# A change to a kernel

A Trainium2 kernel in Tile for eight cores. Each change is traced through the code before it is run; then its result is given, and at the end why.

## The inputs

From the reference program:

~~~python
kernel_name = 'mk_early_fusion_d1_tok_img1024_r4_37cdb2'
~~~

The reference program's inputs, by name, type and shape, before any split over the cores:

~~~text
x: bfloat16 [4, 5, 128, 128]
txt: bfloat16 [4, 512, 256]
L0_tok_W: bfloat16 [320, 256]
L0_tok_gamma: bfloat16 [256]
L0_attn_norm_w: bfloat16 [256]
L0_attn_Wq: bfloat16 [256, 1024]
L0_attn_Wkv: bfloat16 [256, 2048]
L0_attn_Wout: bfloat16 [1024, 256]
L0_attn_Wg: bfloat16 [256, 16]
L0_ffn_gate_w: bfloat16 [256, 8]
L0_ffn_w1: bfloat16 [8, 256, 1024]
L0_ffn_w2: bfloat16 [8, 1024, 256]
~~~

## The kernel

This version passes the check below.

~~~python
from contextlib import ExitStack
import concourse.bass as bass
import concourse.tile as tile
from concourse import mybir
from concourse.libnrt import PhysicalAddress, logical_to_physical_core_id
from concourse.masks import make_identity
from concourse.replica_groups import get_dma_mask_from_physical
BF = mybir.dt.bfloat16
FH = mybir.dt.float16
F32 = mybir.dt.float32
ACTF = mybir.ActivationFunctionType
ALU = mybir.AluOpType
AX = mybir.AxisListType
PSUM = bass.MemoryType.PSUM
ORDERED = {mybir.EngineType.PE, mybir.EngineType.DVE, mybir.EngineType.Activation}
POOL = mybir.EngineType.Pool
SP = mybir.EngineType.SP
P = 128
NT = 6
NCORES = 8
SLOTS = 192
EPS = 1e-5
RMS_EPS = 1.1920928955078125e-07
CHUNKS = ((0, 2), (2, 4), (4, 6))
SHIFT, SAFE_MIN, SAFE_MAX = 18.0, 1e-30, 1e30
SCORE = 100.0
def input_shard_spec():
    b = ("core_a", "core_b")
    return {
        "x": (b, None, None, None),
        "txt": (b, None, None),
        "L0_attn_Wq": (None, "hbm"),
        "L0_attn_Wout": ("hbm", None),
        "L0_attn_Wg": (None, "hbm"),
        "L0_ffn_w1": ("hbm", None, None),
        "L0_ffn_w2": ("hbm", None, None),
    }
def on_act(e, j):
    return j < NT - 2 or (e != 3 if j == NT - 2 else e % 2 == 0)
def in_turn(*steps):
    steps = list(steps)
    while steps:
        for step in list(steps):
            try:
                next(step)
            except StopIteration:
                steps.remove(step)
def rank_of(arm):
    return arm.logical % NCORES
def route(arm, rank):
    logical = arm.logical - arm.logical % NCORES + rank
    phys = logical_to_physical_core_id(logical, arm.node_id_4, trn_type="TRN2")
    pa = PhysicalAddress.from_phys(phys, node_id=arm.node_id_4)
    return pa.pnc, pa.rid, get_dma_mask_from_physical(int(arm) % 128, phys)
def kernel(tc: tile.TileContext, ins: dict, outs: list) -> None:
    with ExitStack() as est:
        Kernel(tc, ins, outs[0], est).run()
class Kernel:
    def __init__(self, tc, ins, out, est):
        self.tc, self.nc, self.ins, self.out, self.est = tc, tc.nc, ins, out, est
        self.cp = est.enter_context(tc.tile_pool(name="const", bufs=1))
        self.wp = est.enter_context(tc.tile_pool(name="work", bufs=3))
        self.groups = [list(range(NCORES))]
    def run(self):
        tc, cp = self.tc, self.cp
        self.recv = cp.tile([P, NT, 256], FH, name="recv")
        self.recv2 = cp.tile([P, NT, 256], FH, name="recv2")
        self.fin = cp.tile([P, 4, NT, 256], BF, name="fin")
        self.flags = cp.tile([P, NCORES, 16], F32, name="flags")
        self.nc.vector.memset(self.recv2[:].rearrange("p j c -> p (j c)").bitcast(F32), 0.0)
        shared = [self.recv[:], self.recv2[:], self.fin[:], self.flags[:]]
        self.true_max = False
        with tc.collective(replica_groups=self.groups, shared_outs=shared, sems=NT + 2 * len(CHUNKS) + 1) as cc:
            self.cc = cc
            self.loads()
            self.consts()
            self.layer()
        unsafe = self.nc.values_load(self.flag[0:1, 0:1], min_val=0, max_val=1)
        with tc.If(unsafe > 0):
            self.again()
    def again(self):
        tc, nc, cp = self.tc, self.nc, self.cp
        self.true_max = True
        self.unlimit = cp.tile([P, 1], F32, name="unlimit")
        nc.vector.reciprocal(out=self.unlimit[:], in_=self.limit[:])
        nc.vector.tensor_scalar(out=self.unlimit[:], in0=self.unlimit[:], scalar1=0.125, scalar2=None, op0=ALU.mult)
        self.headsel = cp.tile([8, 8, P], BF, name="headsel")
        nc.gpsimd.memset(self.headsel[:], 1.0)
        nc.gpsimd.affine_select(
            out=self.headsel[:], in_=self.headsel[:], compare_op=ALU.is_equal, fill=0.0, base=0,
            pattern=[[-1, 8], [0, P]], channel_multiplier=1,
        )
        shared = [self.recv[:], self.recv2[:], self.fin[:]]
        with tc.collective(replica_groups=self.groups, shared_outs=shared, sems=NT + 2 * len(CHUNKS)) as cc:
            self.cc = cc
            self.layer()
    def layer(self):
        tc = self.tc
        with tc.tile_pool(name="ps_a", bufs=4, space=PSUM) as sp, tc.tile_pool(
            name="ps_m", bufs=2, space=PSUM
        ) as mp, tc.tile_pool(name="ps_g", bufs=2, space=PSUM) as gp, tc.tile_pool(name="pt", bufs=22) as ptp:
            self.sp, self.mp, self.gp, self.ptp = sp, mp, gp, ptp
            if not self.true_max:
                self.alloc()
            with tc.manual_schedule(engines=ORDERED):
                self.stages()
        with tc.tile_pool(name="ep", bufs=1, reuse_waits="tile") as ep:
            self.moe(ep)
    def stages(self):
        fast = not self.true_max
        groups = [(i, g) for i in range(NT) for g in range(i + 1)]
        slots = [[] for _ in range(len(groups) + 12)]
        for i in range(NT):
            first, last = i * (i + 1) // 2, i * (i + 1) // 2 + i
            for slot, step, args in (
                (first + (i + 2) // 2, self.values, (i, 0)),
                (last + 1, self.values, (i, 1)),
                (last + 3, self.turn_values, (i,)),
                (last + 4, self.project, (i,)),
                (last + 8, self.residual, (i,)),
                (last + 9, self.turn_residual, (i,)),
                (last + 10, self.gate, (i,)),
                (last + 11, self.keys, (i,)),
                (last + 13, self.turn_keys, (i,)),
                (last + 14, self.keep_keys, (i,)),
            ):
                if slot < len(groups) - 1:
                    slots[slot].append((step, args))
        self.blk = [{} for _ in range(NT)]
        self.kept = {}
        if fast:
            self.tokens()
        else:
            self.scores(*groups[0])
            self.scores(*groups[1])
        for n in range(len(groups)):
            if n + 2 < len(groups):
                self.scores(*groups[n + 2])
            in_turn(*(step(*args) for step, args in slots[n]))
            if fast and n == 4:
                self.late_consts()
        l = NT - 1
        cmp = [self.compare(j) for j in range(NT)]
        in_turn(self.values(l, 1), self.keys(l - 2))
        in_turn(self.turn_keys(l - 2), cmp[0])
        in_turn(self.turn_values(l), self.keep_keys(l - 2), self.residual(l - 1))
        in_turn(self.project(l), self.turn_residual(l - 1), cmp[1])
        in_turn(self.gate(l - 1), self.count(0))
        in_turn(cmp[2], self.keys(l - 1))
        in_turn(self.turn_keys(l - 1), self.count(1))
        in_turn(self.keep_keys(l - 1), cmp[3])
        in_turn(self.residual(l), self.count(2))
        in_turn(self.turn_residual(l), *(self.normal(i) for i in range(l - 1)))
        next(cmp[4])
        in_turn(self.gate(l), self.count(3))
        next(cmp[4])
        in_turn(self.keys(l))
        in_turn(self.turn_keys(l), cmp[4])
        in_turn(self.keep_keys(l))
        in_turn(cmp[5], self.count(l - 1), self.normal(l - 1))
        if fast:
            self.send_check()
        in_turn(self.count(l), self.normal(l))
    def limiter(self):
        nc, cp, wp = self.nc, self.cp, self.wp
        ps = self.mp.tile([P, 2], F32, name="misc")
        nc.tensor.matmul(ps[:], lhsT=self.onesf[:], rhs=self.squares[:], start=True, stop=True)
        tot = wp.tile([P, 2], F32, name="tot")
        nc.vector.tensor_copy(out=tot[:], in_=ps[:])
        prod = wp.tile([P, 1], F32, name="prod")
        nc.vector.tensor_scalar(
            out=prod[:], in0=tot[:, 0:1], scalar1=tot[:, 1:2], scalar2=1e-30, op0=ALU.mult, op1=ALU.add
        )
        nc.gpsimd.tensor_tensor(out=prod[:], in0=prod[:], in1=self.mhalf[:, 0:1], op=ALU.pow)
        self.limit = cp.tile([P, 1], F32, name="limit")
        nc.vector.tensor_scalar(
            out=self.limit[:], in0=prod[:], scalar1=32.0 * SCORE, scalar2=1.0, op0=ALU.mult, op1=ALU.min
        )
    def send_check(self):
        nc, wp, cc = self.nc, self.wp, self.cc
        l = self.lall[:].rearrange("p i h -> p (i h)")
        ok = wp.tile([P, 2, NT * 8], F32, name="ok")
        nc.vector.tensor_scalar(out=ok[:, 0], in0=l, scalar1=1.0 / SAFE_MAX, scalar2=None, op0=ALU.is_ge)
        nc.vector.scalar_tensor_tensor(
            out=ok[:, 1], in0=l, scalar=1.0 / SAFE_MIN, in1=ok[:, 0], op0=ALU.is_le, op1=ALU.mult
        )
        mine = wp.tile([P, 16], F32, name="mine")
        nc.vector.memset(mine[:], 0.0)
        nc.vector.tensor_reduce(out=mine[:, 0:1], in_=ok[:, 1], axis=AX.X, op=ALU.min)
        nc.vector.scalar_tensor_tensor(
            out=mine[:, 0:1], in0=self.limit[:], scalar=1.0, in1=mine[:, 0:1], op0=ALU.is_ge, op1=ALU.mult
        )
        cc.remote_dma_broadcast_einops(
            self.flags[:], mine[:], remote_sem=cc.sems[NT + 2 * len(CHUNKS)], repeat="R p f -> S p R f"
        )
    def read_check(self, pool):
        nc, cp, wp, cc = self.nc, self.cp, self.wp, self.cc
        cc.wait_inc(cc.sems[NT + 2 * len(CHUNKS)], 16, acquire=[self.flags[:]])
        ok = wp.tile([P, 1], BF, name="okall")
        nc.vector.tensor_reduce(out=ok[:], in_=self.flags[:, :, 0], axis=AX.X, op=ALU.min)
        ps = pool.tile([1, 1], F32, name="pg")
        nc.tensor.matmul(ps[:], lhsT=ok[:], rhs=self.ones[:, 0:1], start=True, stop=True)
        self.flag = cp.tile([1, 1], mybir.dt.int32, name="flag")
        nc.vector.tensor_scalar(out=self.flag[:], in0=ps[:], scalar1=P - 0.5, scalar2=None, op0=ALU.is_lt)
    def minus_max(self, i):
        nc, wp, tok, nb = self.nc, self.wp, slice(i * P, (i + 1) * P), i + 1
        neg = wp.tile([P, 8], BF, name="neg")
        for h in range(8):
            m, r = h // 2, slice(64 * (h % 2), 64 * (h % 2) + 64)
            mx = wp.tile([P, 3], F32, name="rowmax")
            nc.vector.memset(mx[:], -3.0e38)
            for c in range(0, i, 4):
                n = min(4, i - c) * P
                ps = self.sp.tile([P, 512], F32, name="sps")
                nc.tensor.matmul(
                    ps[:, 0:n], lhsT=self.qT[r, m, tok], rhs=self.kT[r, m, c * P : c * P + n], start=True, stop=True
                )
                nc.vector.tensor_reduce(out=mx[:, c // 4 : c // 4 + 1], in_=ps[:, 0:n], axis=AX.X, op=ALU.max)
            ps = self.sp.tile([P, P], F32, name="sps")
            nc.tensor.matmul(ps[:], lhsT=self.qT[r, m, tok], rhs=self.kT[r, m, tok], start=True, stop=True)
            own = wp.tile([P, P], F32, name="diag")
            nc.vector.tensor_copy(out=own[:], in_=ps[:])
            nc.gpsimd.affine_select(
                out=own[:], in_=own[:], compare_op=ALU.is_ge, fill=-3.0e38, base=0, pattern=[[-1, P]],
                channel_multiplier=1,
            )
            nc.vector.tensor_reduce(out=mx[:, 2:3], in_=own[:], axis=AX.X, op=ALU.max)
            nc.vector.tensor_reduce(out=neg[:, h : h + 1], in_=mx[:], axis=AX.X, op=ALU.max, negate=True)
        ps = self.mp.tile([8, P], BF, name="misc")
        nc.tensor.transpose(ps[:], neg[:], self.identb[:])
        rows = wp.tile([8, P], BF, name="negT")
        nc.vector.tensor_copy(out=rows[:], in_=ps[:])
        return rows
    def loads(self):
        nc, ins, cp = self.nc, self.ins, self.cp
        x = ins["x"]
        self.x3 = x3 = cp.tile([40, 2048], BF, name="x3")
        def image(c, eng):
            eng.dma_start(
                out=x3[c * 8 : (c + 1) * 8, :].rearrange("p (i w) -> p i w", i=16),
                in_=x[0, c].rearrange("(i p) w -> p i w", p=8),
            )
        self.txt_sb = cp.tile([P, 4, 256], BF, name="txt_sb")
        nc.gpsimd.dma_start(out=self.txt_sb[:], in_=ins["txt"][0].rearrange("(j p) d -> p j d", p=P))
        self.tokw = cp.tile([40, 8, 256], BF, name="tokw")
        nw = cp.tile([P, 2], BF, name="nw")
        self.gamma = cp.tile([P, 256], BF, name="gamma")
        wq = cp.tile([P, 2, 512], BF, name="wq")
        wk = cp.tile([P, 2, 512], BF, name="wk")
        wv = cp.tile([P, 2, 512], BF, name="wv")
        wg = cp.tile([P, 2, 8], BF, name="wg")
        wkv = ins["L0_attn_Wkv"].rearrange("(k p) d -> p k d", p=P)
        nc.scalar.dma_start(out=self.tokw[:], in_=ins["L0_tok_W"].rearrange("(k q) d -> k q d", q=8))
        for c in range(5):
            image(c, (nc.sync, nc.scalar)[c % 2])
        nc.sync.dma_start(out=nw[:], in_=ins["L0_attn_norm_w"].rearrange("(k p) -> p k", p=P))
        nc.sync.dma_start(out=wq[:], in_=ins["L0_attn_Wq"].rearrange("(k p) d -> p k d", p=P))
        para = nc.scalar.partition_id() % 2
        nc.scalar.dma_start(out=wk[:], in_=wkv[:, :, bass.ds(para * 512, 512)])
        nc.sync.dma_start(
            out=self.gamma[:], in_=ins["L0_tok_gamma"][:].unsqueeze(0).broadcast_to([P, 256])
        )
        nc.scalar.dma_start(out=wv[:], in_=wkv[:, :, bass.ds(para * 512 + 1024, 512)])
        par = nc.sync.partition_id() % 2
        nc.gpsimd.dma_start(out=wg[:], in_=ins["L0_attn_Wg"].rearrange("(k p) d -> p k d", p=P))
        self.warm = cp.tile([P, 1], F32, name="warm0")
        nc.vector.memset(self.warm[:], 0.0)
        self.nw, self.nwf = nw, cp.tile([P, 2], F32, name="nwf")
        self.raw = {"q": wq, "k": wk, "v": wv, "g": wg}
        self.w16 = {n: cp.tile([P, 2, 8 if n == "g" else 512], FH, name="w16" + n) for n in "qkvg"}
        self.squares = cp.tile([P, 2], F32, name="squares")
        self.wo = cp.tile([P, 4, 256], BF, name="wo")
        nc.sync.dma_start(out=self.wo[:], in_=ins["L0_attn_Wout"].rearrange("(k p) d -> p k d", p=P))
        self.gw = cp.tile([P, 2, 8], BF, name="gw")
        gwv = ins["L0_ffn_gate_w"].rearrange("(k p) d -> p k d", p=P)
        nc.sync.dma_start(out=self.gw[:, :, 0:4], in_=gwv[:, :, bass.ds(par * 4, 4)])
        nc.sync.dma_start(out=self.gw[:, :, 4:8], in_=gwv[:, :, bass.ds(4 - par * 4, 4)])
        self.w1 = cp.tile([P, 4, 2, 1024], BF, name="w1")
        self.w2 = cp.tile([P, 4, 8, 256], BF, name="w2")
        for e in range(4):
            nc.sync.dma_start(out=self.w1[:, e], in_=ins["L0_ffn_w1"][e].rearrange("(k p) h -> p k h", p=P))
            nc.sync.dma_start(out=self.w2[:, e], in_=ins["L0_ffn_w2"][e].rearrange("(k p) c -> p k c", p=P))
    def fold(self, name):
        nc = self.nc
        src, dst = self.raw[name], self.w16[name]
        for k in range(2):
            w = self.nwf[:, k : k + 1]
            if name in "qv":
                nc.scalar.activation(out=dst[:, k], in_=src[:, k], func=ACTF.Copy, scale=w)
            else:
                eng = nc.vector if name == "k" else nc.gpsimd
                eng.tensor_scalar(out=dst[:, k], in0=src[:, k], scalar1=w, scalar2=None, op0=ALU.mult)
    def square(self, name):
        sq, n = self.wp.tile([P, 2, 256], FH, name="sq"), "qk".index(name)
        self.nc.scalar.activation(
            out=sq[:], in_=self.w16[name][:, :, ::2], func=ACTF.Square, accum_out=self.squares[:, n : n + 1]
        )
    def consts(self):
        nc, cp = self.nc, self.cp
        self.mhalf = cp.tile([P, 4], F32, name="mhalf")
        nc.gpsimd.memset(self.mhalf[:], -0.5)
        self.onesf = cp.tile([P, P], F32, name="onesf")
        nc.gpsimd.memset(self.onesf[:], 1.0)
        self.ident = cp.tile([P, P], FH, name="ident")
        make_identity(nc, self.ident[:])
        self.vv = cp.tile([P, NT, 8, 65], FH, name="vv")
        nc.gpsimd.memset(self.vv[:, :, :, 64:65], 2.0)
        self.kk = cp.tile([P, NT, 2, 4, 32], FH, name="kk")
        nc.vector.memset(self.kk[:], 1.0)
        nc.gpsimd.memset(self.kk[:, :, 1, :, 2:4], -1.0)
        self.kT2 = cp.tile([P, 2, NT * P], FH, name="kT2")
        tie = cp.tile([P, 2, 4, 32], BF, name="tie")
        nc.gpsimd.memset(tie[:], 2.0**-16)
        pidx = cp.tile([P, 4], F32, name="pidx")
        nc.gpsimd.iota(pidx[:], [[0, 4]], base=0, channel_multiplier=1, allow_small_or_imprecise_dtypes=True)
        for n, sign in ((0, 1.0), (1, -1.0)):
            nc.gpsimd.tensor_scalar(
                out=tie[:, n, :, n], in0=pidx[:], scalar1=sign * 2.0**-16, scalar2=None, op0=ALU.mult
            )
        self.tie = tie
        self.tieT = cp.tile([P, 2, P], BF, name="tieT")
        self.mean256 = cp.tile([P, P], BF, name="mean256")
        nc.gpsimd.memset(self.mean256[:], 1.0 / 256)
        self.identb = cp.tile([P, P], BF, name="identb")
        make_identity(nc, self.identb[:])
        self.iota = cp.tile([P, SLOTS], BF, name="iota")
        nc.gpsimd.iota(
            self.iota[:], [[1, SLOTS]], base=0, channel_multiplier=0, allow_small_or_imprecise_dtypes=True
        )
        self.alpha = cp.tile([P, NT, 4], F32, name="alpha")
        self.beta = cp.tile([P, NT, 4], F32, name="beta")
        nc.gpsimd.memset(self.alpha[:], 0.5)
        for j in range(NT):
            rows = [
                (64.0 * (j + 1) if on_act(e, j) else 0.0) - 1.0
                + sum(64 if on_act(e, k) else 128 for k in range(j + 1, NT))
                for e in range(4)
            ]
            for e in range(4):
                if not on_act(e, j):
                    nc.gpsimd.memset(self.alpha[:, j, e : e + 1], 1.0)
            for v in sorted(set(rows)):
                where = [e for e in range(4) if rows[e] == v]
                step = where[1] - where[0] if len(where) > 1 else 1
                if where == list(range(where[0], where[-1] + 1, step)):
                    nc.gpsimd.memset(self.beta[:, j, where[0] : where[-1] + 1 : step], v)
                else:
                    for e in where:
                        nc.gpsimd.memset(self.beta[:, j, e : e + 1], v)
        self.ones = cp.tile([P, 2], BF, name="ones")
        nc.gpsimd.memset(self.ones[:, 0:1], 1.0)
        nc.gpsimd.memset(self.ones[:, 1:2], 0.5)
    def norm_stats(self, srcs, name, bias, scale):
        nc, wp, n = self.nc, self.wp, len(srcs)
        mv = wp.tile([P, n, 2], F32, name=name + "_mv")
        st = wp.tile([P, n, 6], F32, name=name + "_st")
        for k, src in enumerate(srcs):
            nc.vector.bn_stats(out=st[:, k], in_=src)
        for k in range(n):
            nc.vector.bn_aggr(out=mv[:, k], in_=st[:, k])
        ve = wp.tile([P, n], F32, name=name + "_ve")
        nc.vector.tensor_scalar(out=ve[:], in0=mv[:, :, 1], scalar1=scale, scalar2=bias, op0=ALU.mult, op1=ALU.add)
        rs = wp.tile([P, n], F32, name=name + "_rs")
        nc.gpsimd.tensor_tensor(out=rs[:], in0=ve[:], in1=self.mhalf[:, 0:n], op=ALU.pow)
        return [(mv[:, k, 0:1], rs[:, k : k + 1]) for k in range(n)]
    def mean_var(self, src, name, mv=None):
        nc, wp = self.nc, self.wp
        st = wp.tile([P, 6], F32, name=name + "_st")
        nc.vector.bn_stats(out=st[:], in_=src)
        if mv is None:
            mv = wp.tile([P, 2], F32, name=name + "_mv")[:]
        nc.vector.bn_aggr(out=mv, in_=st[:])
        return mv
    def normalize(self, out, src, mean, rstd):
        self.nc.vector.tensor_scalar(
            out=out, in0=src, scalar1=mean, scalar2=rstd, op0=ALU.subtract, op1=ALU.mult
        )
    def transpose2(self, dst, src, pool, name):
        nc = self.nc
        tp = pool.tile([P, 2, P], FH, name=name)
        for k in range(2):
            nc.tensor.transpose(tp[:, k], src[:, k * P : (k + 1) * P], self.ident[:])
        nc.vector.tensor_copy(out=dst, in_=tp[:])
    def tokens(self):
        nc, cp = self.nc, self.cp
        h0i = cp.tile([P, 2, 256], F32, name="h0i")
        self.h0 = [h0i[:, 0], h0i[:, 1]] + [self.txt_sb[:, j] for j in range(4)]
        x3v = self.x3[:].rearrange("k (n q) -> k n q", q=8)
        hps, T = [], range(2, NT)
        for j in range(2):
            hp = self.sp.tile([P, 256], F32, name="sps")
            for q in range(8):
                nc.tensor.matmul(
                    hp[:], lhsT=x3v[:, j * P : (j + 1) * P, q], rhs=self.tokw[:, q], start=q == 0, stop=q == 7
                )
            hps.append(hp)
        nc.scalar.activation(out=self.warm[:], in_=self.warm[:], func=ACTF.Exp)
        nc.scalar.copy(out=self.nwf[:], in_=self.nw[:])
        stats = self.norm_stats([self.h0[j] for j in T], "ln1", RMS_EPS * EPS, 1.0 + RMS_EPS)
        self.fold("q")
        self.square("q")
        mv0 = self.image_mean(hps[0])
        xn = [self.centred(self.h0[j], *stats[j - 2]) for j in (2, 3)]
        self.fold("k")
        self.square("k")
        self.fold("v")
        self.fold("g")
        st0 = self.image_stats(*mv0)
        self.turn(2, xn[0])
        mv1 = self.image_mean(hps[1])
        self.turn(3, xn[1])
        self.limiter()
        self.qkv(2)
        x0 = self.centred(mv0[1][:], *st0[:2])
        xn += [self.centred(self.h0[j], *stats[j - 2]) for j in (4, 5)]
        self.turn(0, x0)
        st1 = self.image_stats(*mv1)
        self.qkv(3)
        self.turn(4, xn[2])
        self.qkv(0)
        x1 = self.centred(mv1[1][:], *st1[:2])
        self.turn(5, xn[3])
        self.scores(0, 0)
        self.qkv(4)
        self.turn(1, x1)
        self.qkv(5)
        self.qkv(1)
        self.scores(1, 0)
        for j, (mv, st) in enumerate(((mv0, st0), (mv1, st1))):
            nc.gpsimd.tensor_scalar(out=h0i[:, j], in0=mv[1][:], scalar1=st[2], scalar2=None, op0=ALU.mult)
    def late_consts(self):
        nc, cp = self.nc, self.cp
        gps = self.mp.tile([P, 8], F32, name="misc")
        for k in range(2):
            nc.tensor.matmul(gps[:], lhsT=self.mean256[:], rhs=self.gw[:, k], start=k == 0, stop=k == 1)
        self.gwc = cp.tile([P, 2, 8], FH, name="gwc")
        for k in range(2):
            nc.vector.tensor_tensor(out=self.gwc[:, k], in0=self.gw[:, k], in1=gps[:], op=ALU.subtract)
        tp = self.mp.tile([P, 2, P], BF, name="misc")
        for n in range(2):
            nc.tensor.transpose(tp[:, n], self.tie[:, n].rearrange("p e c -> p (e c)"), self.identb[:])
        nc.vector.tensor_copy(out=self.tieT[:], in_=tp[:])
    def image_mean(self, hp):
        nc, wp = self.nc, self.wp
        mv = self.mean_var(hp[:], "tok")
        u = wp.tile([P, 256], F32, name="u")
        nc.vector.scalar_tensor_tensor(
            out=u[:], in0=hp[:], scalar=mv[:, 0:1], in1=self.gamma[:], op0=ALU.subtract, op1=ALU.mult
        )
        ve = wp.tile([P, 2], F32, name="tok_ve")
        nc.vector.tensor_scalar(out=ve[:, 0:1], in0=mv[:, 1:2], scalar1=EPS, scalar2=None, op0=ALU.add)
        t = wp.tile([P, 1], F32, name="tok_t")
        nc.vector.tensor_scalar(
            out=t[:], in0=mv[:, 1:2], scalar1=RMS_EPS * EPS, scalar2=RMS_EPS * EPS * EPS, op0=ALU.mult, op1=ALU.add
        )
        return t, u, ve
    def image_stats(self, t, u, ve):
        nc, wp = self.nc, self.wp
        mu = self.mean_var(u[:], "tokg")
        nc.vector.scalar_tensor_tensor(
            out=ve[:, 1:2], in0=mu[:, 1:2], scalar=1.0 + RMS_EPS, in1=t[:], op0=ALU.mult, op1=ALU.add
        )
        rs = wp.tile([P, 2], F32, name="tok_rs")
        nc.gpsimd.tensor_tensor(out=rs[:], in0=ve[:], in1=self.mhalf[:, 0:2], op=ALU.pow)
        return mu[:, 0:1], rs[:, 1:2], rs[:, 0:1]
    def centred(self, src, mean, rs):
        xn = self.wp.tile([P, 256], FH, name="xn", bufs=4)
        self.normalize(xn[:], src, mean, rs)
        return xn
    def turn(self, j, xn):
        self.transpose2(self.xT[:, :, j * P : (j + 1) * P], xn, self.mp, "misc")
    def alloc(self):
        cp = self.cp
        self.xT = cp.tile([P, 2, NT * P], FH, name="xT")
        self.qT = cp.tile([P, 4, NT * P], FH, name="qT")
        self.kT = cp.tile([P, 4, NT * P], FH, name="kT")
        self.gtanh = cp.tile([P, NT, 8], F32, name="gtanh")
        self.lall = cp.tile([P, NT, 8], F32, name="lall")
        self.own = cp.tile([P, NT, 256], FH, name="own")
        self.hn = cp.tile([P, NT, 256], FH, name="hn")
        self.h1 = cp.tile([P, NT, 256], FH, name="h1")
        self.rank = cp.tile([P, 4, NT], F32, name="rank")
    def qkv(self, i):
        nc, tok = self.nc, slice(i * P, (i + 1) * P)
        for name, dst in (("q", self.qT), ("k", self.kT)):
            ps = self.sp.tile([P, 4, P], F32, name="sps")
            w = self.w16[name]
            for m in range(4):
                for k in range(2):
                    nc.tensor.matmul(
                        ps[:, m], lhsT=w[:, k, m * P : (m + 1) * P], rhs=self.xT[:, k, tok], start=k == 0, stop=k == 1
                    )
            if name == "q":
                nc.scalar.mul(out=dst[:, :, tok], in_=ps[:], mul=self.limit[:])
            else:
                nc.vector.tensor_copy(out=dst[:, :, tok], in_=ps[:])
        ps = self.sp.tile([P, 512], F32, name="sps")
        for k in range(2):
            nc.tensor.matmul(ps[:], lhsT=self.xT[:, k, tok], rhs=self.w16["v"][:, k], start=k == 0, stop=k == 1)
        copy = nc.vector.tensor_copy if i < 2 else nc.scalar.copy
        copy(out=self.vv[:, i, :, 0:64], in_=ps[:].rearrange("p (h d) -> p h d", h=8))
        gp = self.mp.tile([P, 8], F32, name="misc")
        for k in range(2):
            nc.tensor.matmul(gp[:], lhsT=self.xT[:, k, tok], rhs=self.w16["g"][:, k], start=k == 0, stop=k == 1)
        nc.scalar.activation(out=self.gtanh[:, i], in_=gp[:], func=ACTF.Tanh, scale=0.5)
    def scores(self, i, g):
        nc, nb = self.nc, i + 1
        if g == 0:
            self.rows = self.minus_max(i) if self.true_max else None
        rows = self.rows
        shift, scale = (0.0, self.unlimit[:]) if self.true_max else (-SHIFT, 0.125)
        sps = [self.sp.tile([P, 4, P], F32, name="sps") for _ in range(2)]
        diag = []
        for s in range(4):
            m, j = divmod(4 * g + s, nb)
            if j == i:
                diag.append(s)
            for hh in range(2):
                r = slice(64 * hh, 64 * hh + 64)
                nc.tensor.matmul(
                    sps[hh][:, s], lhsT=self.kT[r, m, j * P : (j + 1) * P], rhs=self.qT[r, m, i * P : (i + 1) * P],
                    start=True, stop=rows is None,
                )
                if rows is not None:
                    nc.tensor.matmul(
                        sps[hh][:, s], lhsT=self.headsel[:, 2 * m + hh], rhs=rows[:], start=False, stop=True
                    )
        for hh in range(2):
            pt = self.ptp.tile([P, 4, P], BF, name="pt")
            nc.scalar.activation(out=pt[:], in_=sps[hh][:], func=ACTF.Exp, scale=scale, bias=shift)
            if diag:
                step = diag[1] - diag[0] if len(diag) > 1 else 1
                v = pt[:, diag[0] : diag[-1] + 1 : step]
                nc.gpsimd.affine_select(
                    out=v, in_=v, compare_op=ALU.is_ge, fill=0.0, base=0,
                    pattern=[[0, len(diag)], [1, P]], channel_multiplier=-1,
                )
            for s in range(4):
                m, j = divmod(4 * g + s, nb)
                self.blk[i][2 * m + hh, j] = pt[:, s]
    def values(self, i, half):
        nc, wp, blk, b0 = self.nc, self.wp, self.blk[i], 4 * half
        if half == 0:
            self.kept["osb", i] = wp.tile([P, 8, 64], FH, name="osb")
        osb = self.kept["osb", i]
        ops = self.mp.tile([P, 4, 65], F32, name="misc")
        for hh in range(4):
            for j in range(i + 1):
                nc.tensor.matmul(
                    ops[:, hh], lhsT=blk[b0 + hh, j], rhs=self.vv[:, j, b0 + hh], start=j == 0, stop=j == i
                )
        yield
        rl = self.lall[:, i, b0 : b0 + 4]
        nc.vector.reciprocal(out=rl, in_=ops[:, :, 64])
        yield
        sc = wp.tile([P, 4], F32, name="sc")
        nc.vector.scalar_tensor_tensor(
            out=sc[:], in0=self.gtanh[:, i, b0 : b0 + 4], scalar=1.0, in1=rl, op0=ALU.add, op1=ALU.mult
        )
        yield
        nc.vector.tensor_tensor(
            out=osb[:, b0 : b0 + 4], in0=ops[:, :, 0:64], in1=sc[:].unsqueeze(2).broadcast_to([P, 4, 64]),
            op=ALU.mult,
        )
    def turn_values(self, i):
        nc = self.nc
        tps = self.mp.tile([P, 4, P], FH, name="misc")
        of = self.kept.pop(("osb", i))[:].rearrange("p h d -> p (h d)")
        for k in range(4):
            nc.tensor.transpose(tps[:, k], of[:, k * P : (k + 1) * P], self.ident[:])
        yield
        oT = self.kept["oT", i] = self.wp.tile([P, 4, P], FH, name="oT")
        nc.vector.tensor_copy(out=oT[:], in_=tps[:])
    def project(self, i):
        nc, cc, oT = self.nc, self.cc, self.kept.pop(("oT", i))
        wps = self.mp.tile([P, 256], F32, name="misc")
        for k in range(4):
            nc.tensor.matmul(wps[:], lhsT=oT[:, k], rhs=self.wo[:, k], start=k == 0, stop=k == 3)
        yield
        nc.vector.scalar_tensor_tensor(
            out=self.own[:, i], in0=self.h0[i], scalar=0.5, in1=wps[:], op0=ALU.mult, op1=ALU.add
        )
        for arm in self.tc.SwitchCoreId([POOL]):
            pid, rid, mask = route(arm, rank_of(arm) ^ 1)
            cc.remote_dma(
                self.recv[:, i], self.own[:, i], remote_sem=cc.sems[i], pid=pid, routing_id=rid, dma_engine_mask=mask
            )
    def residual(self, i):
        nc, wp, cc = self.nc, self.wp, self.cc
        cc.wait_inc(cc.sems[i], 16, acquire=[self.recv[:, i]])
        h1 = self.h1[:, i]
        nc.vector.tensor_tensor(out=h1, in0=self.own[:, i], in1=self.recv[:, i], op=ALU.add)
        yield
        st = wp.tile([P, 6], F32, name="ln2_st")
        nc.vector.bn_stats(out=st[:], in_=h1)
        yield
        mv = wp.tile([P, 2], F32, name="ln2_mv", bufs=NT)
        nc.vector.bn_aggr(out=mv[:], in_=st[:])
        yield
        ve = wp.tile([P, 1], F32, name="ln2_ve")
        nc.vector.tensor_scalar(out=ve[:], in0=mv[:, 1:2], scalar1=EPS, scalar2=None, op0=ALU.add)
        rs = wp.tile([P, 1], F32, name="ln2_rs", bufs=NT)
        nc.gpsimd.tensor_tensor(out=rs[:], in0=ve[:], in1=self.mhalf[:, 0:1], op=ALU.pow)
        self.kept["ln2", i] = mv[:, 0:1], rs[:]
    def turn_residual(self, i):
        nc = self.nc
        tp = self.gp.tile([P, 2, P], FH, name="post")
        for k in range(2):
            nc.tensor.transpose(tp[:, k], self.h1[:, i, k * P : (k + 1) * P], self.ident[:])
        yield
        hT = self.kept["hT", i] = self.wp.tile([P, 2, P], FH, name="hT")
        nc.vector.tensor_copy(out=hT[:], in_=tp[:])
    def gate(self, i):
        nc, wp = self.nc, self.wp
        hT, rs = self.kept.pop(("hT", i)), self.kept["ln2", i][1]
        gp = self.gp.tile([P, 8], F32, name="post")
        for k in range(2):
            nc.tensor.matmul(gp[:], lhsT=hT[:, k], rhs=self.gwc[:, k], start=k == 0, stop=k == 1)
        yield
        mx = wp.tile([P, 1], F32, name="mx")
        nc.vector.tensor_reduce(out=mx[:], in_=gp[:], axis=AX.X, op=ALU.max, negate=True)
        yield
        nb = wp.tile([P, 1], F32, name="nb")
        nc.vector.tensor_tensor(out=nb[:], in0=mx[:], in1=rs, op=ALU.mult)
        ex = wp.tile([P, 8], F32, name="ex")
        se = wp.tile([P, 1], F32, name="se")
        nc.scalar.activation(out=ex[:], in_=gp[:], func=ACTF.Exp, scale=rs, bias=nb[:], accum_out=se[:])
        self.kept["ex", i] = ex, se
    def keys(self, i):
        nc, wp = self.nc, self.wp
        ex, se = self.kept.pop(("ex", i))
        rse = wp.tile([P, 1], F32, name="rse")
        nc.vector.reciprocal(out=rse[:], in_=se[:])
        yield
        flat = self.kk[:, i].rearrange("p n e c -> p (n e c)")
        hi, lo = (flat[:, c : c + 252].rearrange("p (n r) -> p n r", n=2)[:, :, 0:97:32] for c in (2, 3))
        full = wp.tile([P, 4], F32, name="full")
        for dst, src in ((hi, ex[:, 0:4].unsqueeze(1).broadcast_to([P, 2, 4])), (full[:], ex[:, 0:4])):
            nc.vector.tensor_scalar(
                out=dst, in0=src, scalar1=rse[:], scalar2=2.0**14, op0=ALU.mult, op1=ALU.mult
            )
        yield
        nc.vector.tensor_tensor(
            out=lo, in0=full[:].unsqueeze(1).broadcast_to([P, 2, 4]), in1=hi, op=ALU.subtract
        )
    def turn_keys(self, i):
        nc = self.nc
        tp = self.kept["keys", i] = self.gp.tile([P, 2, P], FH, name="post")
        for n in range(2):
            nc.tensor.transpose(tp[:, n], self.kk[:, i, n].rearrange("p e c -> p (e c)"), self.ident[:])
        yield
    def keep_keys(self, i):
        self.nc.vector.tensor_copy(
            out=self.kT2[:, :, i * P : (i + 1) * P], in_=self.kept.pop(("keys", i))[:]
        )
        yield
    def normal(self, i):
        mean, rs = self.kept.pop(("ln2", i))
        self.normalize(self.hn[:, i], self.h1[:, i], mean, rs)
        yield
    def compare(self, j):
        nc, wp, n = self.nc, self.wp, (j + 1) * P
        pieces = [(c0, min(n, c0 + 512)) for c0 in range(0, n, 512)]
        racc = wp.tile([P, len(pieces), 4], F32, name=f"racc{len(pieces)}")
        G = [wp.tile([P, NT * P], BF, name="G", bufs=8) for _ in range(4)]
        self.kept["G", j] = racc, G
        for e in range(4):
            for x, (c0, c1) in enumerate(pieces):
                rows, trow = slice(32 * e, 32 * e + 4), slice(32 * e, 32 * e + 2)
                w, last = c1 - c0, c1 == n
                dps = self.sp.tile([P, 512], F32, name="sps")
                nc.tensor.matmul(
                    dps[:, 0:w], lhsT=self.kT2[rows, 0, j * P : (j + 1) * P], rhs=self.kT2[rows, 1, c0:c1],
                    start=True, stop=not last, tile_position=(32 * e, 0),
                )
                if last:
                    nc.tensor.matmul(
                        dps[:, w - P : w], lhsT=self.tieT[trow, 0], rhs=self.tieT[trow, 1], start=False, stop=True,
                        tile_position=(32 * e, 0),
                    )
                acc = racc[:, x, e : e + 1]
                if on_act(e, j):
                    nc.scalar.activation(
                        out=G[e][:, c0:c1], in_=dps[:, 0:w], func=ACTF.Sign, bias=2.0**-60, accum_out=acc
                    )
                else:
                    nc.vector.tensor_scalar(
                        out=G[e][:, c0:c1], in0=dps[:, 0:w], scalar1=0.0, scalar2=0.0, op0=ALU.is_ge, op1=ALU.add,
                        accum_out=acc,
                    )
            yield
    def count(self, j):
        nc, wp = self.nc, self.wp
        racc, G = self.kept.pop(("G", j))
        if j:
            cs = self.mp.tile([P, 4, NT], F32, name="misc")
            for e in range(4):
                k = 1 if on_act(e, j) else 0
                for i in range(j):
                    nc.tensor.matmul(
                        cs[:, e, i : i + 1], lhsT=G[e][:, i * P : (i + 1) * P], rhs=self.ones[:, k : k + 1],
                        start=True, stop=True,
                    )
        if j == NT - 1:
            warm = wp.tile([P, 4], F32, name="warm")
            nc.scalar.activation(out=warm[:], in_=racc[:, 1], func=ACTF.Gelu)
        yield
        row = racc[:, 0]
        if racc.shape[1] == 2:
            nc.vector.tensor_tensor(out=row, in0=row, in1=racc[:, 1], op=ALU.add)
        t2 = wp.tile([P, 4], F32, name="t2")
        nc.vector.tensor_tensor(out=t2[:], in0=row, in1=self.alpha[:, j], op=ALU.mult)
        yield
        nc.vector.tensor_tensor(out=self.rank[:, :, j], in0=t2[:], in1=self.beta[:, j], op=ALU.add)
        yield
        if j:
            r = self.rank[:, :, 0:j]
            nc.vector.tensor_tensor(out=r, in0=r, in1=cs[:, :, 0:j], op=ALU.subtract)
    def moe(self, ep):
        nc, tc, rank = self.nc, self.tc, self.rank
        oh = ep.tile([P, NT, 4, SLOTS], FH, name="oh")
        xin = ep.tile([P, 4, 2, SLOTS], FH, name="xin")
        hT = ep.tile([P, 4, 8, SLOTS], FH, name="hTe")
        ohT = ep.tile([P, 6, NT * P], FH, name="ohT")
        y = ep.tile([P, 6, 256], FH, name="y")
        psl = ep.tile([P, 6], F32, name="psl")
        facc = ep.tile([P, NT, 256], F32, name="facc")
        part = ep.tile([P, NT, 256], FH, name="part")
        res = ep.tile([P, NT, 256], BF, name="res")
        for e in range(4):
            for j in range(NT):
                nc.vector.tensor_scalar(
                    out=oh[:, j, e], in0=self.iota[:], scalar1=rank[:, e, j : j + 1], scalar2=None,
                    op0=ALU.is_equal,
                )
        with tc.tile_pool(name="ps_e", bufs=2, space=PSUM) as pp:
            for q in range(2):
                pair = a, b = (2 * q, 2 * q + 1)
                parts = [[(a, 0, 0, P)], [(a, P, 0, 64), (b, 0, 64, 64)], [(b, 64, 0, P)]]
                for e in pair:
                    ps = pp.tile([P, 2, SLOTS], F32, name="pg")
                    for cb in range(2):
                        for j in range(NT):
                            nc.tensor.matmul(
                                ps[:, cb], lhsT=self.hn[:, j, cb * P : (cb + 1) * P], rhs=oh[:, j, e],
                                start=j == 0, stop=j == NT - 1,
                            )
                    nc.vector.tensor_copy(out=xin[:, e], in_=ps[:])
                for e in pair:
                    for m in range(0, 8, 2):
                        ps = pp.tile([P, 2, SLOTS], F32, name="pu")
                        for mm in range(2):
                            for k in range(2):
                                nc.tensor.matmul(
                                    ps[:, mm], lhsT=self.w1[:, e, k, (m + mm) * P : (m + mm + 1) * P],
                                    rhs=xin[:, e, k], start=k == 0, stop=k == 1,
                                )
                        nc.scalar.activation(out=hT[:, e, m : m + 2], in_=ps[:], func=ACTF.Gelu)
                for c, segs in enumerate(parts):
                    c += 3 * q
                    tp = pp.tile([P, NT * P], FH, name="pt2", bufs=1)
                    src = oh[:].rearrange("p j e s -> p j (e s)")[:, :, c * P : (c + 1) * P]
                    for j in range(NT):
                        nc.tensor.transpose(tp[:, j * P : (j + 1) * P], src[:, j], self.ident[:])
                    nc.vector.tensor_copy(out=ohT[:, c], in_=tp[:])
                    pps = pp.tile([P, 1], F32, name="pg")
                    for e, s0, p0, n in segs:
                        for j in range(NT):
                            nc.tensor.matmul(
                                pps[p0 : p0 + n], lhsT=oh[:, j, e, s0 : s0 + n], rhs=self.kk[:, j, 1, e, 0:1],
                                start=j == 0, stop=j == NT - 1,
                            )
                    nc.vector.tensor_scalar(
                        out=psl[:, c : c + 1], in0=pps[:], scalar1=2.0**-14, scalar2=None, op0=ALU.mult
                    )
                for c, segs in enumerate(parts):
                    c += 3 * q
                    ps = pp.tile([P, 256], F32, name="py", bufs=1)
                    for k in range(8):
                        for e, s0, p0, n in segs:
                            nc.tensor.matmul(
                                ps[p0 : p0 + n], lhsT=hT[:, e, k, s0 : s0 + n], rhs=self.w2[:, e, k],
                                start=k == 0, stop=k == 7,
                            )
                    nc.vector.tensor_scalar(
                        out=y[:, c], in0=ps[:], scalar1=psl[:, c : c + 1], scalar2=None, op0=ALU.mult
                    )
                for j in range(NT):
                    ps = pp.tile([P, 256], F32, name="po")
                    for c in range(3 * q, 3 * q + 3):
                        nc.tensor.matmul(
                            ps[:], lhsT=ohT[:, c, j * P : (j + 1) * P], rhs=y[:, c], start=c == 3 * q,
                            stop=c == 3 * q + 2,
                        )
                    if q == 0:
                        nc.vector.scalar_tensor_tensor(
                            out=facc[:, j], in0=self.h1[:, j], scalar=0.5, in1=ps[:], op0=ALU.mult, op1=ALU.add
                        )
                    else:
                        nc.vector.tensor_tensor(out=part[:, j], in0=facc[:, j], in1=ps[:], op=ALU.add)
                    if not (q or j or self.true_max):
                        self.read_check(pp)
                    if q and j + 1 in [c1 for _, c1 in CHUNKS]:
                        self.swap_halves(part, j // 2)
        for c in range(len(CHUNKS)):
            self.to_rank0(part, res, c)
    def swap_halves(self, part, c):
        cc, js = self.cc, slice(*CHUNKS[c])
        for arm in self.tc.SwitchCoreId([POOL]):
            r = rank_of(arm)
            pid, rid, mask = route(arm, r ^ 1)
            theirs = slice(64, 128) if r % 2 == 0 else slice(0, 64)
            cc.remote_dma(
                self.recv2[theirs, js], part[theirs, js], remote_sem=cc.sems[NT + c], pid=pid, routing_id=rid,
                dma_engine_mask=mask,
            )
    def to_rank0(self, part, res, c):
        nc, cc, fin, js = self.nc, self.cc, self.fin, slice(*CHUNKS[c])
        cc.wait_inc(cc.sems[NT + c], 16, acquire=[self.recv2[:, js]])
        nc.vector.tensor_tensor(out=res[:, js], in0=part[:, js], in1=self.recv2[:, js], op=ALU.add)
        sem = cc.sems[NT + len(CHUNKS) + c]
        outv = self.out.rearrange("b (j p) d -> p b j d", p=P)
        for arm in self.tc.SwitchCoreId([POOL, SP]):
            r = rank_of(arm)
            if r != 0:
                pid, rid, mask = route(arm, 0)
                mine = slice(64, 128) if r % 2 else slice(0, 64)
                cc.remote_dma(
                    fin[mine, r // 2, js], res[mine, js], remote_sem=sem, pid=pid, routing_id=rid, dma_engine_mask=mask
                )
            else:
                nc.sync.dma_start(out=outv[0:64, 0, js], in_=res[0:64, js])
                cc.wait_inc(sem, 3 * 16 + 4 * 8, acquire=[fin[:, :, js]])
                nc.sync.dma_start(out=outv[64:128, 0, js], in_=fin[64:128, 0, js])
                for j in range(*CHUNKS[c]):
                    nc.sync.dma_start(out=outv[:, 1:4, j], in_=fin[:, 1:4, j])
~~~

## The check

Each version is built for the chip and then run in the instruction-level simulator with its race detector on. The run must end, and the outputs must be finite and agree with the reference within bounds. A version can fail by a data race, a semaphore race, a deadlock, NaN or inf, wrong values, a read of memory that it has not written, or a refusal by the build. The simulator fills memory that was never written with NaN and refuses most reads of bytes that still belong to an earlier tile. Tile gives a tile its slot at its first write; tiles of one tag take their slots in the order in which the code first writes them, while other ready work may be reordered; a deadlock over slots is found when the kernel is built. The race detector takes semaphore waits and drains, with what follows from them, as order. Queue order serves between TensorE's matmuls and transposes, except in the row-tile case below; on another engine it does not order a compute instruction's write after an earlier compute instruction's read, whatever the distance. It also counts as data races, when nothing orders them, two engines on one PSUM bank and 32-partition quadrant, reads included; two matmuls from different row tiles of one tiling mode into one bank and quadrant; and two Pool instructions in which different Q7 cores both read or both write the same 16 partitions, the cores being counted from each operand's start partition. A wait on an engine's compute instruction covers its earlier compute instructions. Most reads of SBUF or PSUM bytes last written under another tensor's name are refused, padding included.

## Change 1, to the kernel above

~~~diff
--- before.py
+++ after.py
@@ -36,7 +36,7 @@
         "L0_ffn_w2": ("hbm", None, None),
     }
 def on_act(e, j):
-    return j < NT - 2 or (e != 3 if j == NT - 2 else e % 2 == 0)
+    return j < NT - 2 or (e != 3 if j == NT - 2 else e != 2)
 def in_turn(*steps):
     steps = list(steps)
     while steps:
@@ -124,7 +124,7 @@
                 (last + 13, self.turn_keys, (i,)),
                 (last + 14, self.keep_keys, (i,)),
             ):
-                if slot < len(groups) - 1:
+                if slot < len(groups) - 2:
                     slots[slot].append((step, args))
         self.blk = [{} for _ in range(NT)]
         self.kept = {}
@@ -141,26 +141,32 @@
                 self.late_consts()
         l = NT - 1
         cmp = [self.compare(j) for j in range(NT)]
-        in_turn(self.values(l, 1), self.keys(l - 2))
-        in_turn(self.turn_keys(l - 2), cmp[0])
-        in_turn(self.turn_values(l), self.keep_keys(l - 2), self.residual(l - 1))
-        in_turn(self.project(l), self.turn_residual(l - 1), cmp[1])
-        in_turn(self.gate(l - 1), self.count(0))
+        in_turn(self.values(l, 1), self.keep_keys(l - 3))
+        in_turn(self.gate(l - 2), cmp[0])
+        in_turn(self.turn_values(l), self.keys(l - 2))
+        in_turn(self.project(l), self.residual(l - 1))
+        in_turn(self.turn_keys(l - 2), self.turn_residual(l - 1), cmp[1])
+        in_turn(self.gate(l - 1), self.keep_keys(l - 2), self.count(0))
         in_turn(cmp[2], self.keys(l - 1))
         in_turn(self.turn_keys(l - 1), self.count(1))
-        in_turn(self.keep_keys(l - 1), cmp[3])
-        in_turn(self.residual(l), self.count(2))
-        in_turn(self.turn_residual(l), *(self.normal(i) for i in range(l - 1)))
+        in_turn(self.residual(l), self.keep_keys(l - 1))
+        in_turn(self.turn_residual(l), cmp[3], self.count(2))
         next(cmp[4])
         in_turn(self.gate(l), self.count(3))
         next(cmp[4])
-        in_turn(self.keys(l))
-        in_turn(self.turn_keys(l), cmp[4])
+        in_turn(self.keys(l), *(self.normal(i) for i in range(l - 1)))
+        next(cmp[4])
+        in_turn(self.turn_keys(l), self.normal(l - 1))
         in_turn(self.keep_keys(l))
-        in_turn(cmp[5], self.count(l - 1), self.normal(l - 1))
-        if fast:
-            self.send_check()
-        in_turn(self.count(l), self.normal(l))
+        next(cmp[5])
+        in_turn(cmp[4], self.normal(l))
+        next(cmp[5])
+        in_turn(self.count(l - 1))
+        self.last = cmp[5]
+        self.finish(0)
+        next(cmp[5])
+        self.finish(1)
+        next(cmp[5])
     def limiter(self):
         nc, cp, wp = self.nc, self.cp, self.wp
         ps = self.mp.tile([P, 2], F32, name="misc")
@@ -479,6 +485,7 @@
         self.own = cp.tile([P, NT, 256], FH, name="own")
         self.hn = cp.tile([P, NT, 256], FH, name="hn")
         self.h1 = cp.tile([P, NT, 256], FH, name="h1")
+        self.oh = cp.tile([P, NT, 4, SLOTS], FH, name="oh")
         self.rank = cp.tile([P, 4, NT], F32, name="rank")
     def qkv(self, i):
         nc, tok = self.nc, slice(i * P, (i + 1) * P)
@@ -664,7 +671,7 @@
         racc = wp.tile([P, len(pieces), 4], F32, name=f"racc{len(pieces)}")
         G = [wp.tile([P, NT * P], BF, name="G", bufs=8) for _ in range(4)]
         self.kept["G", j] = racc, G
-        for e in range(4):
+        for e in (0, 1, 3, 2) if j == NT - 1 else range(4):
             for x, (c0, c1) in enumerate(pieces):
                 rows, trow = slice(32 * e, 32 * e + 4), slice(32 * e, 32 * e + 2)
                 w, last = c1 - c0, c1 == n
@@ -701,9 +708,6 @@
                         cs[:, e, i : i + 1], lhsT=G[e][:, i * P : (i + 1) * P], rhs=self.ones[:, k : k + 1],
                         start=True, stop=True,
                     )
-        if j == NT - 1:
-            warm = wp.tile([P, 4], F32, name="warm")
-            nc.scalar.activation(out=warm[:], in_=racc[:, 1], func=ACTF.Gelu)
         yield
         row = racc[:, 0]
         if racc.shape[1] == 2:
@@ -716,9 +720,30 @@
         if j:
             r = self.rank[:, :, 0:j]
             nc.vector.tensor_tensor(out=r, in0=r, in1=cs[:, :, 0:j], op=ALU.subtract)
+    def finish(self, e):
+        nc, j = self.nc, NT - 1
+        racc, G = self.kept["G", j]
+        act = on_act(e, j)
+        cs = self.mp.tile([P, NT], F32, name="misc") if e < 2 else self.ep_psum.tile([P, NT], F32, name="pg")
+        for i in range(j):
+            nc.tensor.matmul(
+                cs[:, i : i + 1], lhsT=G[e][:, i * P : (i + 1) * P], rhs=self.ones[:, act : act + 1],
+                start=True, stop=True,
+            )
+        row, rank = racc[:, 0, e : e + 1], self.rank[:, e]
+        nc.vector.tensor_tensor(out=row, in0=row, in1=racc[:, 1, e : e + 1], op=ALU.add)
+        nc.vector.tensor_tensor(out=rank[:, 0:j], in0=rank[:, 0:j], in1=cs[:, 0:j], op=ALU.subtract)
+        nc.vector.tensor_scalar(
+            out=rank[:, j:NT], in0=row, scalar1=0.5 if act else 1.0, scalar2=(64.0 * NT if act else 0.0) - 1.0,
+            op0=ALU.mult, op1=ALU.add,
+        )
+        for j in range(NT):
+            nc.vector.tensor_scalar(
+                out=self.oh[:, j, e], in0=self.iota[:], scalar1=rank[:, j : j + 1], scalar2=None, op0=ALU.is_equal
+            )
     def moe(self, ep):
         nc, tc, rank = self.nc, self.tc, self.rank
-        oh = ep.tile([P, NT, 4, SLOTS], FH, name="oh")
+        oh = self.oh
         xin = ep.tile([P, 4, 2, SLOTS], FH, name="xin")
         hT = ep.tile([P, 4, 8, SLOTS], FH, name="hTe")
         ohT = ep.tile([P, 6, NT * P], FH, name="ohT")
@@ -727,13 +752,8 @@
         facc = ep.tile([P, NT, 256], F32, name="facc")
         part = ep.tile([P, NT, 256], FH, name="part")
         res = ep.tile([P, NT, 256], BF, name="res")
-        for e in range(4):
-            for j in range(NT):
-                nc.vector.tensor_scalar(
-                    out=oh[:, j, e], in0=self.iota[:], scalar1=rank[:, e, j : j + 1], scalar2=None,
-                    op0=ALU.is_equal,
-                )
         with tc.tile_pool(name="ps_e", bufs=2, space=PSUM) as pp:
+            self.ep_psum = pp
             for q in range(2):
                 pair = a, b = (2 * q, 2 * q + 1)
                 parts = [[(a, 0, 0, P)], [(a, P, 0, 64), (b, 0, 64, 64)], [(b, 64, 0, P)]]
@@ -746,6 +766,13 @@
                                 start=j == 0, stop=j == NT - 1,
                             )
                     nc.vector.tensor_copy(out=xin[:, e], in_=ps[:])
+                if q == 0:
+                    warm = self.wp.tile([P, 1], F32, name="warm")
+                    nc.scalar.activation(out=warm[:], in_=self.kept["G", NT - 1][0][:, 1, 3:4], func=ACTF.Gelu)
+                    self.finish(2)
+                    self.finish(3)
+                    if not self.true_max:
+                        self.send_check()
                 for e in pair:
                     for m in range(0, 8, 2):
                         ps = pp.tile([P, 2, SLOTS], F32, name="pu")
~~~

### Trace

1. The hunks in order.
 - `on_act`: for j=5 ScalarE takes e=0,1,3 and VectorE takes e=2.
 - Slot limit goes from 20 to 19.
 - The tail of `stages` is reordered. `compare(5)` is driven by `next`, `finish(0)` and `finish(1)` are called inside, and `send_check` and `count(5)` leave.
 - `oh` moves from pool `ep` to `cp`.
 - `compare(5)` runs e in the order 0,1,3,2.
 - The Gelu warm-up leaves `count`.
 - New `finish`: PSUM tag "misc" or "pg"; writes `racc`, `rank`, `oh`.
 - In `moe` the `oh` loop leaves. Warm-up, `finish(2)`, `finish(3)` and `send_check` enter at q==0.

2. Does the slot limit lose a step? `len(groups)` is 21, so slots 0 to 18 are kept. `last` is 0,2,5,9,14,20 for i=0..5.
 - i=1: `keep_keys` at 16, kept.
 - i=2: `turn_keys` at 18, kept; `keep_keys` at 19, now dropped. The tail has `self.keep_keys(l - 3)`, which is i=2.
 - i=3: `turn_residual` at 18, kept; `gate` at 19, dropped. The tail has `self.gate(l - 2)`, then keys(3), turn_keys(3), keep_keys(3).
 - i=4: `project` at 18, kept; residual at 22 and all later steps are in the tail.
 - i=5: `values(5,0)` at 15+3=18, kept; `values(5,1)` is in the tail.
 Each step occurs exactly once.

3. Do the `kept` entries and `kT2` columns exist when used? gate(3) pops hT,3 from slot 18, and keys(3) follows in the third tail line. residual(4) precedes turn_residual(4), gate(4) and keys(4); turn_keys(4) and keep_keys(4) follow.
 compare(j) reads `kT2` up to column 128(j+1). cmp[2] comes after keep_keys(2), cmp[3] after keep_keys(3), cmp[4] after keep_keys(4). The first `next(cmp[5])` comes after `in_turn(self.keep_keys(l))`. `normal` pops ln2 only after the matching gate: normal(0..3) beside keys(5), normal(4) beside turn_keys(5), normal(5) later. All are present.

4. Can the cross-core wait in residual stall the ordered engines? residual(4) waits on `cc.sems[4]`, sent by the peer's project(4) at slot 18. The DVE add of residual(4) stands before the `own[:, 5]` add of project(5), but project(4) depends on neither. residual(5) comes five tail lines after project(5). No core needs a later send to pass an earlier wait.

5. PSUM tag "post", two slots. At slot 18, turn_keys(2) and turn_residual(3) hold both. The copy to hT frees one and keep_keys(2) the other, before gate(3).
 Later, keys(3) and turn_residual(4) hold both, then gate(4) asks. turn_residual(4) was copied in the line before. Even if gate(4) had to take the keys slot, keep_keys(3) on DVE waits for nothing from gate(4), and stands ahead of gate's reduce. turn_keys(4) is kept until `in_turn(self.residual(l), self.keep_keys(l - 1))`; turn_residual(5) comes after it. No cycle.

6. Tag "G", eight slots. cmp[0] and cmp[1] fill eight; count(0) precedes cmp[2], and count(1) precedes cmp[3].
 cmp[4] e=0 comes after count(2). Its e=1 comes after count(3), which frees four more. From there cmp[4] and cmp[5] need exactly eight. Writes interleave as cmp4 e2, cmp5 e0, cmp4 e3, cmp5 e1, but all eight slots are free by then. cmp[5]'s G stay until `finish(2)` and `finish(3)`, and no later G is written before them in this layer. `racc2` has two live tiles against three slots.

7. Is every part of cmp[5] issued, and before its reader? The four `next(cmp[5])` calls run e=0,1,3,2. finish(0) stands after the second and finish(1) after the third. finish(2) and finish(3) are in `moe`, after all four. The generator stays suspended past its last yield, where no code remains. cmp[4] gets three `next` calls and `in_turn` for the fourth.

8. Does the ordered part cycle around `finish`? The PE matmuls of finish(0) read G[0], written by ACT from the first `next`. The PE matmuls of cmp5 e=3 follow, and their four "sps" slots are freed by ACT or DVE readers of earlier matmuls. DVE in finish(0) needs `cs` and racc column 0; finish(1) likewise. cmp5 e=2 on DVE stands after finish(1) and needs only PE work already queued. "misc" has two slots: count(4)'s `cs` is read by DVE before finish(0). No loop appears.

9. Are the rank values right? With six tiles, an ACT row gives 0.5·sum + 64·6 − 1 and a DVE row gives sum − 1; `finish` writes these through `0.5 if act else 1.0` and `(64.0 * NT if act else 0.0) - 1.0`.
 For earlier tiles beta counts 64 per later ACT tile and 128 per later DVE tile, through the same `on_act`. For j=4: e0 319+64=383, e1 383, e2 319+128=447, e3 −1+64=63. `where` for 383 is [0,1], a legal range. For j=5, 383 sits at [0,1,3], which is not a range, so single memsets follow; those values go unread. The `ones` column 1 (0.5) serves ACT rows, column 0 serves DVE rows, and `act : act + 1` evaluates to 1:2 or 0:1. The bool start is an int in Python.
 `rank[:, 0:5]` is written by count(0..4) before the subtraction, and count(4) stands before finish(0). Values agree.

10. Is `finish` legal in memory? `cs[:, 0:j]` covers five columns, all written. Each matmul is a group of its own with `start=True`. The Trainium skill's PSUM page says start clears bits over the bank and not data, so finished neighbours survive. The subtraction has one PSUM input, and all operands start at partition 0. ACT's write for e=3 goes to another racc column than those that `finish(0)` and `finish(1)` add into, so those bytes do not meet.

11. `oh` in `cp`: 6·4·192·2 = 9216 bytes leave `ep` and enter `cp`. `ep` then still has about 39 KiB, against 22·1024 = 22 KiB for `pt`; the peak stays at `ep` and its sum does not grow. `alloc` runs only in the first layer, and `self.oh` persists into `again`. q=0 reads e=0,1 and columns 0 to 383; q=1 reads e=2,3. All come after their writers.

12. `moe` PSUM: pg 2, pu 2, pt2 1, py 1, po 2 gives eight banks; `cs` under "pg" adds no slot. `self.ep_psum = pp` stands before use. The warm-up reads racc[:, 1, 3], written by ACT for e=3 in the third `next`.

13. `send_check` now lies outside the ordered block. Could its send fall behind `read_check`'s wait? The broadcast names `self.flags[:]` as destination, and the wait acquires `self.flags[:]`, so a dependency on those bytes stands between them. Its inputs, `lall` and `limit`, are complete before `moe`, and they need no data from another core. How the builder places the wait is not printed, so a small doubt remains. Sem index and amount are unchanged.

14. Weighing: no fault was found. The riskiest new access is `finish`'s read of cmp[5]'s G and racc while cmp[5] is still running. It is closed by the e order `(0, 1, 3, 2)` with `finish(0)` after the second `next` and `finish(1)` after the third. Residual doubts are the unordered `send_check` and the bool slice. The forecast is a pass.

Verdict before the run: it passes the check (chance of passing: 82 in 100).

### Result

The version passed the check.

## Why change 1 passed

A near version read memory that it had not written, or went out of bounds:

~~~text
concourse.bass_interp.WorkerFailure: Worker process crashed during simulation: 7 (exit code 1), 8 (exit code 1)
Worker 7 raised RuntimeError: Attempt to read data for sbuf tensor kT2_171 (id: 35) accessed memory that's uninitialized
(The other workers' errors are in this exception's `raised`, and on stderr.)
~~~

From that version to this one:

~~~diff
--- before.py
+++ after.py
@@ -142,5 +142,5 @@
         l = NT - 1
         cmp = [self.compare(j) for j in range(NT)]
-        in_turn(self.values(l, 1))
+        in_turn(self.values(l, 1), self.keep_keys(l - 3))
         in_turn(self.gate(l - 2), cmp[0])
         in_turn(self.turn_values(l), self.keys(l - 2))
~~~

The place closest to breaking is `kT2`, columns 256 to 383. The new limit `if slot < len(groups) - 2:` keeps slots 0 to 18, since `len(groups)` is 21. `keep_keys(2)` falls on slot 5+14=19, so the loop drops it. In the kernel before the change the limit was 20, and slot 19 ran.

The added tail line `in_turn(self.values(l, 1), self.keep_keys(l - 3))` restores it, because `l - 3` is 2. It stands before `in_turn(cmp[2], self.keys(l - 1))`, the first comparison that reads those columns. No other printed line fills them: `consts` allocates `kT2` without a memset, and only `keep_keys` writes it.

The near version has `in_turn(self.values(l, 1))` alone in that place. Worker 7 then stopped on "kT2_171", memory that is uninitialized. The message names the tensor, not the instruction; the likely reader is a matmul of `compare(2)`. The rule is the check's own: most reads of memory never written are refused. What those columns would hold on a chip was not tried.

The one other step that the new limit drops, `gate(3)`, also stands in the new tail, with its successors, before `cmp[3]`; those successors were already in the old tail.

The trace in hindsight. Steps 2 and 3 decided it: `keep_keys` for i=2 leaves slot 19, reappears in the tail, and precedes cmp[2]. That is the line the near version lacked.

One step is false. Step 6 says "cmp[5]'s G stay until `finish(2)` and `finish(3)`"; the last reader of `G[0]` is `finish(0)` and of `G[1]` is `finish(1)`. The slot count still holds.

Step 13 rested on a guess about how the wait is placed. The settled fact is that `cc.wait_inc` itself holds no engine here; later accesses to the acquired `flags` wait, and the broadcast of `send_check` stands before it in the code, so `send_check` cannot be blocked behind it. The pass settles that doubt and the bool slice for the simulator.

To carry over. When a schedule's cut-off moves, recompute which steps it drops, and find each one again ahead of the first reader of the columns that it writes.
